# A change to a kernel

A Trainium2 kernel in Tile for eight cores. Each change is traced through the code before it is run; then its result is given, and at the end why.

## The inputs

From the reference program:

~~~python
kernel_name = 'mk_seq_preln_d1_jaxref_r4_509993'
~~~

The reference program's inputs, by name, type and shape, before any split over the cores:

~~~text
L0_attn_x: bfloat16 [4, 1024, 256]
L0_attn_qkv_w: bfloat16 [768, 256]
L0_attn_qkv_b: bfloat16 [768]
L0_attn_proj_w: bfloat16 [256, 256]
L0_attn_proj_b: bfloat16 [256]
L0_ffn_centroids: bfloat16 [8, 256]
L0_ffn_ln_g: bfloat16 [8, 256]
L0_ffn_ln_b: bfloat16 [8, 256]
L0_ffn_w1: bfloat16 [8, 1024, 256]
L0_ffn_b1: bfloat16 [8, 1024]
L0_ffn_w2: bfloat16 [8, 256, 1024]
L0_ffn_b2: bfloat16 [8, 256]
~~~

## The kernel

This version passes the check below. Parts that the changes do not touch are left out, as marked.

~~~python
import contextlib
import numpy as np
import concourse.bass as bass
import concourse.tile as tile
from concourse import mybir
from concourse.kernels.custom_comms.mesh import tile_mesh_allgather_device
from concourse.libnrt import PhysicalAddress, get_dma_mask_from_physical, logical_to_physical_core_id
BF = mybir.dt.bfloat16
F32 = mybir.dt.float32
I16 = mybir.dt.int16
I32 = mybir.dt.int32
ACTF = mybir.ActivationFunctionType
OP = mybir.AluOpType
AX = mybir.AxisListType
P = 128
D = 256
H = 16
S = 1024
Q = 512
E = 8
F = 1024
C = 64
WCOLS = 4360
GROUPS = [list(range(8))]
EPS = 1e-5
PRE = 4
SAFE = 4 * (70 / 72) ** 2
OVN = C + 0.5
SHARD = ("core_a", "core_b", "hbm")
def input_shard_spec():
    return {
        "L0_attn_x": (("core_a", "core_b"), None, None),
        "L0_ffn_w1": (SHARD, None, None),
        "L0_ffn_w2": (SHARD, None, None),
        "L0_ffn_b1": (SHARD, None),
        "L0_ffn_b2": (SHARD, None),
        "L0_ffn_ln_g": (SHARD, None),
        "L0_ffn_ln_b": (SHARD, None),
    }
def _tables():
# ... lines 41 to 51 left out
    csk = np.tile(row, (4, 1))
# ... lines 53 to 75 left out
    off = np.tile(256.0 * np.arange(E), (P, 2))
    hm = (np.arange(P)[:, None] // 32 == np.arange(16)[None, :] % 4).astype(np.float64)
    ioe = np.tile(8.0 - np.arange(E), (P, 2))
    consta = np.concatenate([ident, perm, dup], axis=1).astype(bf)
    constb = np.concatenate([upper, np.ones((P, P)), row0, lsel, off, ioe, hm], axis=1).astype(bf)
    slots = np.tile((np.arange(E)[:, None] * 256 + np.arange(C)[None, :]).reshape(1, -1), (P, 1)).astype(np.int16)
    return dict(csk=csk.astype(bf), capq=capq.astype(bf), consta=consta, constb=constb, slots=slots)
def kernel(tc: tile.TileContext, ins: dict, outs: list) -> None:
    nc = tc.nc
    out = outs[0]
    T = {k: nc.inline_tensor(v, name="tab_" + k) for k, v in _tables().items()}
# ... lines 87 to 90 left out
    with contextlib.ExitStack() as es:
# ... lines 92 to 97 left out
        def sb(shape, dt, name, pool=cp, **kw):
            kw.setdefault("tag", name)
            return pool.tile(shape, dt, name=name, **kw)
        def M(shape=(P, 512), dt=F32):
            return psM.tile(list(shape), dt, name="M")
# ... lines 103 to 105 left out
        nc.vector.memset(zero[:], 0.0)
        mhalf = sb([P, 4], F32, "mhalf")
        nc.vector.memset(mhalf[:], -0.5)
        xk = sb([P, 8, D], BF, "xk")
        xv = x[0].rearrange("(t p) d -> p t d", p=P)
# ... lines 111 to 118 left out
        nc.sync.dma_start(out=bq[:], in_=ins["L0_attn_qkv_b"].rearrange("(t p) -> t p", p=P))
        w1n = sb([P, 8, D], BF, "w1n")
        nc.scalar.dma_start(out=w1n[:], in_=ins["L0_ffn_w1"][0].rearrange("(t p) d -> p t d", p=P))
        gb = sb([2, D], BF, "gb")
        nc.sync.dma_start(out=gb[0:1, :], in_=ins["L0_ffn_ln_g"][:, :])
        nc.sync.dma_start(out=gb[1:2, :], in_=ins["L0_ffn_ln_b"][:, :])
        b1o = sb([8, P], BF, "b1o")
        nc.sync.dma_start(out=b1o[:], in_=ins["L0_ffn_b1"][0].rearrange("(t p) -> t p", p=P))
        csk = sb([P, S], BF, "csk")
        nc.sync.dma_start(out=csk[:, 0:512], in_=T["csk"][:, 0:512])
        capq = sb([P, 64 + Q + 1], BF, "capq")
        nc.sync.dma_start(out=capq[:], in_=T["capq"][bass.ds(par, 1)].rearrange("o p c -> p (o c)"))
        cap, csq = capq[:, 0:64], capq[:, 64:64 + Q]
        nc.sync.dma_start(out=wq[:, 4:6, :], in_=wqv[:, 4:6, :])
        vb = sb([P, D], BF, "vb")
        nc.sync.dma_start(out=vb[:], in_=ins["L0_attn_qkv_b"][512:768].partition_broadcast(P))
        nc.sync.dma_start(out=xk[:, 4:8, :], in_=xv[:, 4:8, :])
        w2n = sb([P, 2, F], BF, "w2n")
        nc.sync.dma_start(out=w2n[:], in_=ins["L0_ffn_w2"][0].rearrange("(t p) d -> p t d", p=P))
        nc.sync.dma_start(out=csk[:, 512:1024], in_=T["csk"][:, 512:1024])
        b2o = sb([P, D], BF, "b2o")
        nc.sync.dma_start(out=b2o[:], in_=ins["L0_ffn_b2"][0].partition_broadcast(P))
        cb = sb([P, 436], BF, "cb")
        nc.sync.dma_start(out=cb[:], in_=T["constb"][:, :])
        upper, ones, row0 = cb[:, 0:128], cb[:, 128:256], cb[:, 256:384]
        lsel, off, ioe = cb[:, 384:388], cb[:, 388:404], cb[:, 404:420]
        pw = sb([P, 2, D], BF, "pw")
        nc.sync.dma_start(out=pw[:], in_=ins["L0_attn_proj_w"].rearrange("(t p) d -> p t d", p=P))
        cen = sb([E, D], BF, "cen")
        nc.sync.dma_start(out=cen[:], in_=ins["L0_ffn_centroids"][:, :])
        xq = sb([P, 4, D], BF, "xq")
        nc.sync.dma_start(
            out=xq[:].unsqueeze(2),
            in_=x[0].rearrange("(t p two) d -> p t two d", t=4, p=P, two=2)[:, :, bass.ds(par, 1), :],
        )
        pb = sb([P, D], BF, "pb")
        nc.sync.dma_start(out=pb[:], in_=ins["L0_attn_proj_b"][:].partition_broadcast(P))
        pbr = sb([2, P], BF, "pbr")
        nc.sync.dma_start(out=pbr[:], in_=ins["L0_attn_proj_b"].rearrange("(t p) -> t p", p=P))
        slots = sb([P, 512], I16, "slots")
        nc.sync.dma_start(out=slots[:], in_=T["slots"][:, :])
        v32 = sb([P, 8, H, 32], BF, "v32")
        xT = sb([P, 2, S], BF, "xT")
        xh = sb([P, 8, D], BF, "xh")
        mv = sb([P, 8, 2], F32, "mv")
        wT = sb([P, 2, 2, 512], BF, "wT")
        bT = sb([P, 6], BF, "bT")
        bias = sb([P, 2, 4], F32, "bias")
        k32 = sb([P, 4, S], BF, "k32")
        q32 = sb([P, 4, Q], BF, "q32")
        q32m = [sb([P, 2, 4, 256], BF, "q32m")]
        wvT = sb([P, 2, D], BF, "wvT")
        mine = sb([P, WCOLS], BF, "mine")
        every = sb([P, 8, WCOLS], BF, "every")
        w1r = sb([P, 2, F], BF, "w1r")
        gbT = sb([P, 2, 2], F32, "gbT")
        lnbT = sb([P, 2], BF, "lnbT")
        b1T = sb([P, 8], F32, "b1T")
        b1p = sb([P, 8], BF, "b1p")
        attnT = sb([P, 2, Q], BF, "attnT")
        an = sb([P, 4, 2, P], BF, "an")
        projT = sb([P, 2, 272], BF, "projT")
        ptd = [sb([P, 2, 512], BF, "ptd%d" % i) for i in range(5)]
        ptx = [sb([P, 2, 512], BF, "ptx%d" % i, tag=t) for i, t in enumerate(("hat", "cep", "fin"))]
        pty = sb([P, 2, 2, 512], BF, "pty", tag="xg")
        ptda = [t[:] for t in ptd + ptx] + [pty[:, 0], pty[:, 1]]
        ptd = [t[:] for t in ptd]
        xqT = sb([P, 2, Q], BF, "xqT")
        cT = sb([P, 2, 16], BF, "cT")
        pbT = sb([P, 2], BF, "pbT")
        mv2 = sb([P, 4, 2], F32, "mv2")
        hat = sb([P, 4, D], BF, "hat")
        base = sb([P, 4, D], F32, "base", tag="xk")
        alpha = sb([P, 4], F32, "alpha")
        oh = sb([P, 4, 8], BF, "oh")
        pos = sb([P, 4], F32, "pos")
        sel = sb([P, 4, 512], BF, "sel", tag="w1n")
        selT = sb([P, 2, 4, 256], BF, "selT", tag="xh")
        xg = sb([P, 2, 2, 512], BF, "xg")
        ysb = sb([P, 2, 4, D], BF, "ysb", tag="w1r")
        cep = sb([P, 4, D], BF, "cep")
        fin = sb([P, 2, 512], BF, "fin")
        allf = sb([P, 8, 2, 512], BF, "allf")
        EN = mybir.EngineType
        def keep(n):
            ps = M()
            for _ in range(n):
                nc.tensor.matmul(out=ps[:], lhsT=zero[:, 0:P], rhs=zero[:, 0:1].to_broadcast([P, 512]), start=True, stop=True)
        def A(kind, shape):
            pool = {"S": psS, "O": psO, "M": psM}[kind]
            return pool.tile(list(shape), F32, name=kind)
        def ln_stats(hf):
            for t in range(4 * hf, 4 * hf + 4):
                st = wk.tile([P, 6], F32, name="st")
                nc.vector.bn_stats(out=st[:], in_=xk[:, t, :])
                nc.vector.bn_aggr(out=mv[:, t, :], in_=st[:])
            r = sb([P, 4], F32, "l1_%d" % hf)
            nc.vector.tensor_scalar(out=r[:], in0=mv[:, 4 * hf:4 * hf + 4, 1], scalar1=EPS, scalar2=None, op0=OP.add)
            nc.gpsimd.tensor_tensor(out=r[:], in0=r[:], in1=mhalf[:], op=OP.pow)
            lnr[hf] = r
        lnr = {}
        def ln_xh(hf):
            r = lnr[hf]
            for tt in range(4):
                t = 4 * hf + tt
                nc.vector.tensor_scalar(out=xh[:, t, :], in0=xk[:, t, :], scalar1=mv[:, t, 0:1],
                                        scalar2=r[:, tt:tt + 1], op0=OP.subtract, op1=OP.mult)
        def ln_T(hf, d):
            ps = M((P, 512), BF)
            for tt in range(4):
                nc.tensor.transpose(out=ps[:, tt * P:(tt + 1) * P], in_=xh[:, 4 * hf + tt, d * P:(d + 1) * P],
                                    identity=ident)
            if d == 1 and hf == 0:
                nc.scalar.copy(out=xT[:, d, hf * 512:(hf + 1) * 512], in_=ps[:])
            else:
                nc.vector.tensor_copy(out=xT[:, d, hf * 512:(hf + 1) * 512], in_=ps[:])
        def qkw(qk):
            ps2 = psS.tile([P, 2, 512], F32, name="S")
            for d in range(2):
                for rt in range(2):
                    nc.tensor.matmul(out=ps2[:, d, rt * 256:(rt + 1) * 256],
                                     lhsT=wq[:, 2 * qk + rt, d * P:(d + 1) * P], rhs=perm, start=True, stop=True)
            nc.scalar.copy(out=wT[:, :, qk, :], in_=ps2[:])
        def qkbias():
            ps = M((P, 6), BF)
            nc.tensor.transpose(out=ps[:], in_=bq[:], identity=ident[0:6, 0:6])
            nc.vector.tensor_copy(out=bT[:], in_=ps[:])
            ps = M((P, 8))
            for qk in range(2):
                for g in range(4):
                    nc.tensor.matmul(out=ps[:, qk * 4 + g:qk * 4 + g + 1], lhsT=perm[:, (g % 2) * P:(g % 2 + 1) * P],
                                     rhs=bT[:, 2 * qk + g // 2:2 * qk + g // 2 + 1], start=True, stop=True)
            nc.vector.tensor_copy(out=bias[:].rearrange("p a b -> p (a b)"), in_=ps[:])
        qtmp = {}
        def do_k(hf, g):
            ps = M()
            for d in range(2):
                nc.tensor.matmul(out=ps[:], lhsT=wT[:, d, 1, g * P:(g + 1) * P],
                                 rhs=xT[:, d, hf * 512:(hf + 1) * 512], start=(d == 0), stop=(d == 1))
            nc.vector.scalar_tensor_tensor(out=k32[:, g, hf * 512:(hf + 1) * 512], in0=ps[:],
                                           scalar=bias[:, 1, g:g + 1], in1=csk[:, hf * 512:(hf + 1) * 512],
                                           op0=OP.add, op1=OP.mult)
        def do_q(hf, g):
            ps = M((P, 2, 256))
            for d in range(2):
                nc.tensor.matmul(out=ps[:, 0, :], lhsT=wT[:, d, 0, g * P:(g + 1) * P],
                                 rhs=xT[:, d, hf * 512:(hf + 1) * 512][:, bass.ds(parq, 256, 2)],
                                 start=(d == 0), stop=(d == 1))
            qt = wk.tile([P, 256], BF, name="qt")
            nc.vector.scalar_tensor_tensor(out=qt[:], in0=ps[:, 0, :], scalar=bias[:, 0, g:g + 1],
                                           in1=csq[:, hf * 256:(hf + 1) * 256], op0=OP.add, op1=OP.mult)
            qtmp[hf, g] = (ps, qt)
        def do_qdup(hf, g):
            ps, qt = qtmp.pop((hf, g))
            nc.tensor.matmul(out=ps[:, 1, :], lhsT=dup, rhs=qt[:], start=True, stop=True)
            if hf == 0 and g >= 2:
                nc.scalar.copy(out=q32[:, g, hf * 256:(hf + 1) * 256], in_=ps[:, 1, :])
            else:
                nc.vector.tensor_copy(out=q32[:, g, hf * 256:(hf + 1) * 256], in_=ps[:, 1, :])
            if hf == 1:
                for j in range(4):
                    eng = nc.vector if g == 0 and j < 2 else nc.gpsimd
                    r = slice(32 * j, 32 * j + 32)
                    eng.tensor_copy(out=q32m[g // 2][r, g % 2, j, :], in_=q32[r, g, 256:512])
        def wv():
            ps = M((P, 2, D), BF)
            for d in range(2):
                for rt in range(2):
                    nc.tensor.transpose(out=ps[:, d, rt * P:(rt + 1) * P], in_=wq[:, 4 + rt, d * P:(d + 1) * P],
                                        identity=ident)
            nc.scalar.copy(out=wvT[:], in_=ps[:])
        def do_v(k2):
            ps = M((P, 2, D))
            for i in range(2):
                kt = 2 * k2 + i
                for d in range(2):
                    nc.tensor.matmul(out=ps[:, i, :], lhsT=xT[:, d, kt * P:(kt + 1) * P], rhs=wvT[:, d, :],
                                     start=(d == 0), stop=(d == 1))
            nc.vector.tensor_tensor(out=v32[:, 2 * k2:2 * k2 + 2, :, 0:16],
                                    in0=ps[:].rearrange("p i (h r) -> p i h r", r=16),
                                    in1=vb[:].rearrange("p (h r) -> p h r", r=16).unsqueeze(1).to_broadcast(
                                        [P, 2, H, 16]), op=OP.add)
        def w_small():
            ps = M((P, 12), BF)
            for d in range(2):
                nc.tensor.transpose(out=ps[:, 2 * d:2 * d + 2], in_=gb[:, d * P:(d + 1) * P], identity=ident[0:2, 0:2])
            nc.tensor.transpose(out=ps[:, 4:12], in_=b1o[:], identity=ident[0:8, 0:8])
            nc.vector.tensor_copy(out=gbT[:].rearrange("p a b -> p (a b)"), in_=ps[:, 0:4])
            nc.vector.tensor_copy(out=lnbT[:], in_=ps[:, 0:4].rearrange("p (a b) -> p a b", b=2)[:, :, 1])
            nc.vector.tensor_copy(out=b1T[:], in_=ps[:, 4:12])
        def do_w(i):
            ps = M((P, 8, P), BF)
            pf = ps[:].rearrange("p a b -> p (a b)")
            if i < 2:
# ... lines 313 to 315 left out
                if i == 0:
                    nc.vector.tensor_scalar(out=mine[:, 0:1024], in0=pf, scalar1=gbT[:, 0, 0:1], scalar2=None,
                                            op0=OP.mult)
                else:
                    nc.gpsimd.tensor_scalar(out=mine[:, 1024:2048], in0=w1r[:, 1, :], scalar1=gbT[:, 1, 0:1],
                                            scalar2=None, op0=OP.mult)
            else:
                for k in range(8):
# ... lines 324 to 329 left out
        def w_bias():
# ... lines 331 to 335 left out
            nc.vector.tensor_tensor(out=b1p[:], in0=ps[:], in1=b1T[:], op=OP.add)
            nc.vector.tensor_scalar(out=mine[:, 4096:4104], in0=b1p[:], scalar1=-1.0, scalar2=None, op0=OP.mult)
            ps = M((P, D))
            for ft in range(8):
# ... lines 340 to 344 left out
        def widths(hf, m):
            res = []
            o = 0
            for kt in (2 * m + 1, 2 * m):
                c0 = max(0, 64 * kt - 256 * hf)
                res.append((kt, c0, 256 - c0, o))
                o += 256 - c0
            return res, o
        stiles = {}
        def do_s(u):
            with tc.high_priority():
                do_s_(u)
        def do_e(u):
            with tc.high_priority():
                do_e_(u)
        def do_s_(u):
# ... lines 361 to 364 left out
            else:
                ps = psS.tile([P, 2, 512], F32, name="S")
# ... lines 367 to 378 left out
        def do_e_(u):
            hf, g, m, pr = u
            res, W = widths(hf, m)
            ps = stiles.pop(u)
            if 2 * m >= 4 * hf:
                ring = ptd if hf else ptda
                pt = ring[len(ptiles_used) % len(ring)]
                ptiles_used.append(u)
                o = 64
            else:
                pt = pp.tile([P, 2, 512], BF, name="pt")
                o = 0
            nc.scalar.activation(out=pt[:, :, o:o + W], in_=ps[:, :, 0:W], func=ACTF.Exp, scale=asc[:])
            if o:
                w1 = res[0][2]
                v = pt[:, :, 64:64 + 2 * w1].rearrange("p j (b c) -> p j b c", b=2)[:, :, :, 0:64]
                eng = nc.vector if pr == 1 or (hf, g, m) == (1, 3, 3) else nc.gpsimd
                eng.tensor_tensor(out=v, in0=v,
                                  in1=cap.unsqueeze(1).unsqueeze(1).to_broadcast([P, 2, 2, 64]), op=OP.mult)
            ptiles[u] = pt
        otiles = {}
        def do_pv(hf, g, m):
            res, W = widths(hf, m)
            if m == 0:
                otiles[hf, g] = psO.tile([P, 512], F32, name="O")
            ob = otiles[hf, g]
            o_ = ob[:, 0:2 * 4 * 17].rearrange("p (q j r) -> p q j r", q=2, j=4)
            if hf == 0:
                nc.tensor.matmul(out=ob[:], lhsT=zero[:, 0:P], rhs=zero[:, 0:1].to_broadcast([P, 512]), start=(m == 0),
                                 stop=False, skip_group_check=True)
            pts = [ptiles.pop((hf, g, m, pr)) for pr in range(2)]
            last = (hf, g, m) == (1, 3, 3)
            for _ in range(last):
# ... lines 412 to 423 left out
        def norm_a(hf, g):
            o_ = otiles.pop((hf, g))[:, 0:2 * 4 * 17].rearrange("p (q j r) -> p q j r", q=2, j=4)
            rl = wk.tile([P, 2, 4], F32, name="rl")
            nc.vector.reciprocal(out=rl[:], in_=o_[:, :, :, 16])
            nc.vector.tensor_tensor(
                out=an[:, 2 * hf:2 * hf + 2, g // 2, (g % 2) * 64:(g % 2) * 64 + 64].rearrange(
                    "p q (j r) -> p q j r", r=16),
                in0=o_[:, :, :, 0:16], in1=rl[:].unsqueeze(3).to_broadcast([P, 2, 4, 16]), op=OP.mult)
        def norm_t(hf, c):
            ps = M((P, 2, P), BF)
            for i in range(2):
                nc.tensor.transpose(out=ps[:, i, :], in_=an[:, 2 * hf + i, c, :], identity=ident)
            nc.vector.tensor_copy(out=attnT[:, c, hf * 256:(hf + 1) * 256], in_=ps[:].rearrange("p a b -> p (a b)"))
        chl = sb([E, 2, D], BF, "chl")
        def prep_0():
            sm = sb([E, 1], F32, "sm")
            nc.scalar.activation(out=chl[:, 1, :], in_=cen[:], func=ACTF.Copy, accum_out=sm[:])
            nc.gpsimd.tensor_scalar(out=sm[:], in0=sm[:], scalar1=1.0 / D, scalar2=None, op0=OP.mult)
            cc_ = sb([E, D], F32, "cc_")
            nc.gpsimd.tensor_scalar(out=cc_[:], in0=cen[:], scalar1=sm[:], scalar2=None, op0=OP.subtract)
            nc.gpsimd.tensor_copy(out=chl[:, 0, :], in_=cc_[:])
            nc.gpsimd.tensor_tensor(out=chl[:, 1, :], in0=cc_[:], in1=chl[:, 0, :], op=OP.subtract)
        def prep_T(dt):
            ps = M((P, 2, P), BF)
            for c in range(2):
                nc.tensor.transpose(out=ps[:, c, :], in_=pw[:, dt, c * P:(c + 1) * P], identity=ident)
            nc.vector.tensor_copy(out=projT[:, :, dt * P:(dt + 1) * P], in_=ps[:])
        def prep_c():
            ps = M((P, 36), BF)
            for d in range(2):
                for i in range(2):
                    nc.tensor.transpose(out=ps[:, d * 16 + i * 8:d * 16 + i * 8 + 8],
                                        in_=chl[:, i, d * P:(d + 1) * P], identity=ident[0:8, 0:8])
            nc.tensor.transpose(out=ps[:, 32:34], in_=pbr[:], identity=ident[0:2, 0:2])
            nc.vector.tensor_copy(out=cT[:].rearrange("p a b -> p (a b)"), in_=ps[:, 0:32])
            nc.vector.tensor_copy(out=pbT[:], in_=ps[:, 32:34])
        def prep_cw():
            ps = M((P, 2, 8))
            for g in range(2):
                for i in range(4):
                    dt, hl = i // 2, i % 2
                    nc.tensor.matmul(out=ps[:, g, :], lhsT=pw[:, dt, g * P:(g + 1) * P],
                                     rhs=cT[:, dt, hl * 8:hl * 8 + 8], start=(i == 0), stop=(i == 3))
            nc.vector.tensor_copy(out=projT[:, :, 256:264], in_=ps[:])
            nc.vector.tensor_tensor(out=projT[:, :, 264:272], in0=ps[:], in1=projT[:, :, 256:264], op=OP.subtract)
        def prep_x(d):
            ps = M((P, 4, P), BF)
            for t in range(4):
                nc.tensor.transpose(out=ps[:, t, :], in_=xq[:, t, d * P:(d + 1) * P], identity=ident)
            nc.vector.tensor_copy(out=xqT[:, d, :], in_=ps[:].rearrange("p a b -> p (a b)"))
        x2t = {}
        aft = {}
        def proj_pre(t, exact=False):
            hf, i = t // 2, t % 2
            if i == 0:
                x2t[hf] = A("S" if exact else "M", (P, 2, 256))
                aft[hf] = A("S" if exact else "M", (P, 5, 8))
                nc.tensor.matmul(out=aft[hf][:, 2:4, :], lhsT=ident, rhs=off.rearrange("p (t e) -> p t e", e=8),
                                 start=True, stop=False, skip_group_check=True)
            ps, af = x2t[hf][:, i, :], aft[hf][:, i, :]
            nc.tensor.matmul(out=ps, lhsT=ident, rhs=xq[:, t, :], start=(i == 0), stop=False, skip_group_check=True)
            nc.tensor.matmul(out=ps, lhsT=row0, rhs=pb[:], start=False, stop=False, skip_group_check=True)
            for d in range(2):
                for k in range(2):
                    nc.tensor.matmul(out=af, lhsT=xqT[:, d, t * P:(t + 1) * P], rhs=cT[:, d, 8 * k:8 * k + 8],
                                     start=False, stop=False, skip_group_check=True)
                for k in range(2):
                    nc.tensor.matmul(out=af, lhsT=pbT[:, d:d + 1].to_broadcast([P, P]),
                                     rhs=cT[:, d, 8 * k:8 * k + 8], start=False, stop=False, skip_group_check=True)
        def proj_g(t, g):
            hf, i = t // 2, t % 2
            a = attnT[:, g, t * P:(t + 1) * P]
            for k in range(2):
                nc.tensor.matmul(out=aft[hf][:, i, :], lhsT=a, rhs=projT[:, g, 256 + 8 * k:264 + 8 * k], start=False,
                                 stop=(g == 1), skip_group_check=True)
            nc.tensor.matmul(out=x2t[hf][:, i, :], lhsT=a, rhs=projT[:, g, 0:256], start=False, stop=(g == 1),
                             skip_group_check=True)
        gt = {}
        iv = ioe.rearrange("p (t e) -> p t e", e=8)
        def gate_a(hf):
            ts = [2 * hf, 2 * hf + 1]
            mx = wk.tile([P, 2], F32, name="mx")
            nc.vector.tensor_reduce(out=mx[:], in_=aft[hf][:, 0:2, :], axis=AX.X, op=OP.max)
            sc = wk.tile([P, 2, 8], F32, name="sc")
            for i, t in enumerate(ts):
                nc.vector.scalar_tensor_tensor(out=sc[:, i, :], in0=aft[hf][:, i, :], scalar=mx[:, i:i + 1],
                                               in1=iv[:, i, :], op0=OP.is_ge, op1=OP.mult)
            fi = wk.tile([P, 2], F32, name="fi")
            nc.vector.tensor_reduce(out=fi[:], in_=sc[:], axis=AX.X, op=OP.max)
            o2 = oh[:, 2 * hf:2 * hf + 2, :]
            nc.vector.tensor_tensor(out=o2, in0=iv, in1=fi[:].unsqueeze(2).to_broadcast([P, 2, 8]), op=OP.is_equal)
            gt[hf] = mx
        def gate_st(hf):
            ts = [2 * hf, 2 * hf + 1]
            sts = []
            for t in ts:
                st = wk.tile([P, 6], F32, name="st")
                nc.vector.bn_stats(out=st[:], in_=x2t[hf][:, t % 2, :])
                sts.append(st)
            for t, st in zip(ts, sts):
                nc.vector.bn_aggr(out=mv2[:, t, :], in_=st[:])
            var = mv2[:, 2 * hf:2 * hf + 2, 1]
            rh = wk.tile([P, 4], F32, name="rh")
            nc.vector.tensor_scalar(out=rh[:, 0:2], in0=var, scalar1=1.0 + EPS, scalar2=EPS * EPS, op0=OP.mult,
                                    op1=OP.add)
            nc.vector.tensor_scalar(out=rh[:, 2:4], in0=var, scalar1=EPS, scalar2=None, op0=OP.add)
            for i in (0, 2):
                nc.gpsimd.tensor_tensor(out=rh[:, i:i + 2], in0=rh[:, i:i + 2], in1=mhalf[:, 0:2], op=OP.pow)
            gt["rh", hf] = rh
        def gate_s(hf):
            rh = gt.pop(("rh", hf))
            nm = wk.tile([P, 2], F32, name="nm")
            nc.gpsimd.tensor_tensor(out=nm[:], in0=mv2[:, 2 * hf:2 * hf + 2, 0], in1=rh[:, 0:2], op=OP.mult)
            nc.gpsimd.tensor_scalar(out=nm[:], in0=nm[:], scalar1=-1.0, scalar2=None, op0=OP.mult)
            rr = rh[:, 2:4]
            mr = wk.tile([P, 2], F32, name="mr")
            nc.gpsimd.tensor_tensor(out=mr[:], in0=mv2[:, 2 * hf:2 * hf + 2, 0], in1=rr, op=OP.mult)
            r1 = wk.tile([P, 2], F32, name="r1")
            nc.gpsimd.tensor_scalar(out=r1[:], in0=rr, scalar1=1.0, scalar2=None, op0=OP.add)
            th = wk.tile([P, 2], F32, name="th")
            nc.gpsimd.tensor_tensor(out=th[:], in0=gt.pop(hf)[:], in1=rr, op=OP.mult)
            gt["rh", hf] = rh, nm
            gt["base", hf] = r1, mr, th
        def gate_rank(hf):
            o2 = oh[:, 2 * hf:2 * hf + 2, :]
            rk = aft[hf][:, 2:4, :]
            nc.tensor.matmul(out=rk, lhsT=upper, rhs=o2, start=False, stop=False, skip_group_check=True)
            nc.tensor.matmul(out=rk[:, 1, :], lhsT=ones, rhs=oh[:, 2 * hf, :], start=False, stop=True,
                             skip_group_check=True)
            gt["rk", hf] = rk
        def gate_sel(hf):
            ts = [2 * hf, 2 * hf + 1]
            o2 = oh[:, 2 * hf:2 * hf + 2, :]
            rk = gt.pop(("rk", hf))
            p8 = wk.tile([P, 2, 8], F32, name="p8")
            nc.vector.tensor_tensor(out=p8[:], in0=rk, in1=o2, op=OP.mult)
            nc.vector.tensor_reduce(out=pos[:, 2 * hf:2 * hf + 2], in_=p8[:], axis=AX.X, op=OP.add)
            for t in ts:
                nc.vector.tensor_scalar(out=sel[:, t, :], in0=slots[:], scalar1=pos[:, t:t + 1], scalar2=None,
                                        op0=OP.is_equal)
        def gate_hat(hf):
            rh, nm = gt.pop(("rh", hf))
            t = 2 * hf
            nc.vector.tensor_scalar(out=hat[:, t, :], in0=x2t[hf][:, t % 2, :], scalar1=mv2[:, t, 0:1],
                                    scalar2=rh[:, 0:1], op0=OP.subtract, op1=OP.mult)
            nc.scalar.activation(out=hat[:, t + 1, :], in_=x2t[hf][:, 1, :], func=ACTF.Identity,
                                 bias=nm[:, 1:2], scale=rh[:, 1:2])
        def gate_base(hf):
            r1, mr, th = gt.pop(("base", hf))
            if hf == 1:
                nc.gpsimd.tensor_scalar(out=mr[:], in0=mr[:], scalar1=-1.0, scalar2=None, op0=OP.mult)
            for i, t in enumerate((2 * hf, 2 * hf + 1)):
                if hf == 1:
                    nc.scalar.activation(out=base[:, t, :], in_=x2t[hf][:, i, :], func=ACTF.Identity,
                                         bias=mr[:, i:i + 1], scale=r1[:, i:i + 1])
                    continue
                nc.vector.tensor_scalar(out=base[:, t, :], in0=x2t[hf][:, i, :], scalar1=r1[:, i:i + 1],
                                        scalar2=mr[:, i:i + 1], op0=OP.mult, op1=OP.subtract)
            nc.scalar.activation(out=th[:], in_=th[:], func=ACTF.Tanh, scale=0.5)
            nc.gpsimd.tensor_scalar(out=alpha[:, 2 * hf:2 * hf + 2], in0=th[:], scalar1=0.5, scalar2=0.5, op0=OP.mult,
                                    op1=OP.add)
        def gate_all(hf):
            gate_st(hf)
            gate_a(hf)
            gate_s(hf)
            gate_rank(hf)
            gate_sel(hf)
            gate_hat(hf)
            gate_base(hf)
        def gather_mm(hf, d, kind="M"):
            ps = A(kind, (P, 512))
            for i in range(2):
                t = 2 * hf + i
                nc.tensor.matmul(out=ps[:], lhsT=hat[:, t, d * P:(d + 1) * P], rhs=sel[:, t, :],
                                 start=(i == 0), stop=(i == 1))
            gt["g", hf, d] = ps
        def gather_ev(hf, d):
            ps = gt.pop(("g", hf, d))
            if hf == 1:
                nc.scalar.copy(out=xg[:, hf, d, :], in_=ps[:])
            else:
                nc.vector.tensor_copy(out=xg[:, hf, d, :], in_=ps[:])
        def gather(hf, d):
            gather_mm(hf, d)
            gather_ev(hf, d)
        def mkselT(hf):
            ps = psM.tile([P, 4, 256], BF, name="M")
            for pr in range(4):
                for i in range(2):
                    nc.tensor.transpose(out=ps[:, pr, i * P:(i + 1) * P],
                                        in_=sel[:, 2 * hf + i, pr * P:(pr + 1) * P], identity=ident)
            if hf == 1:
                nc.scalar.copy(out=selT[:, hf], in_=ps[:])
            else:
                nc.vector.tensor_copy(out=selT[:, hf], in_=ps[:])
        hts = {}
        def ffn1_mm(hf, e, kind="M"):
            ps = A(kind, (P, 8, C))
            for f in range(8):
                for d in range(2):
                    nc.tensor.matmul(out=ps[:, f, :],
                                     lhsT=every[:, e, d * 1024 + f * P:d * 1024 + (f + 1) * P],
                                     rhs=xg[:, hf, d, e * C:(e + 1) * C], start=(d == 0), stop=(d == 1))
            hts[hf, e] = ps
        def ffn1_ev(hf, e):
            ps = hts[hf, e]
            ht = wk.tile([P, 8, C], BF, name="ht", bufs=4)
            nc.vector.tensor_tensor(out=ht[:], in0=ps[:],
                                    in1=every[:, e, 4096:4104].unsqueeze(2).to_broadcast([P, 8, C]), op=OP.max)
            hts[hf, e] = ht
        def ffn1(hf, e, kind="M"):
            ffn1_mm(hf, e, kind)
            ffn1_ev(hf, e)
        def ffn2_mm(hf, pr, kind="M"):
            ps = A(kind, (P, D))
            h2 = [hts.pop((hf, 2 * pr + i)) for i in range(2)]
            for f in range(8):
                for i in range(2):
                    nc.tensor.matmul(out=ps[64 * i:64 * i + 64, :], lhsT=h2[i][:, f, :],
                                     rhs=every[:, 2 * pr + i, 2048 + f * 256:2048 + (f + 1) * 256],
                                     start=(f == 0), stop=(f == 7), skip_group_check=True)
            gt["y", hf, pr] = ps
        def ffn2_ev(hf, pr):
            ps = gt.pop(("y", hf, pr))
            nc.vector.tensor_tensor(out=ysb[:, hf, pr, :], in0=ps[:], in1=cep[:, pr, :], op=OP.add)
        def ffn2(hf, pr, kind="M"):
            ffn2_mm(hf, pr, kind)
            ffn2_ev(hf, pr)
        def mkcep():
            ev = every[:, :, 4104:4360].rearrange("p (r two) d -> p two r d", two=2)
            for i in range(2):
                nc.vector.tensor_copy(out=cep[64 * i:64 * i + 64], in_=ev[64 * i:64 * i + 64, i])
        cps = {}
        def comb_mm(hf, pr):
            if pr == 0:
                cps[hf] = [M((P, D)) for _ in range(2)]
            for i in range(2):
                nc.tensor.matmul(out=cps[hf][i][:], lhsT=selT[:, hf, pr, i * P:(i + 1) * P], rhs=ysb[:, hf, pr, :],
                                 start=(pr == 0), stop=(pr == 3))
        def comb_ev(hf):
            for i in range(2):
                t = 2 * hf + i
                nc.vector.scalar_tensor_tensor(out=fin[:, hf, i * D:(i + 1) * D], in0=cps[hf][i][:],
                                               scalar=alpha[:, t:t + 1], in1=base[:, t, :], op0=OP.mult, op1=OP.add)
        ov = out.rearrange("b (t q two) d -> b q two t d", t=4, q=P, two=2)
        def store(hf, cs):
            for c in cs:
                src = fin[:, hf, :] if c == 0 else allf[:, c, hf, :]
                nc.sync.dma_start(out=ov[c // 2][:, c % 2, 2 * hf:2 * hf + 2, :],
                                  in_=src.rearrange("p (t d) -> p t d", t=2))
# ... lines 674 to 677 left out
        def gram(qk):
# ... lines 679 to 685 left out
            rs = wk.tile([P, 4], F32, name="rs")
            nc.vector.tensor_reduce(out=rs[:], in_=ps[:], axis=AX.X, op=OP.add, apply_absolute_value=True)
            b2 = wk.tile([P, 4], F32, name="b2")
            nc.gpsimd.tensor_tensor(out=b2[:], in0=bias[:, qk, :], in1=bias[:, qk, :], op=OP.mult)
            nc.gpsimd.tensor_tensor(out=rs[:], in0=rs[:], in1=b2[:], op=OP.add)
            nc.vector.tensor_reduce(out=gr[:, qk:qk + 1], in_=rs[:], axis=AX.X, op=OP.max)
        def gram_flag():
            g16 = wk.tile([P, 2], BF, name="g16")
            nc.vector.tensor_copy(out=g16[:], in_=gr[:])
            ps = M((P, 2, P))
            for qk in range(2):
                nc.tensor.matmul(out=ps[:, qk, :], lhsT=g16[:, qk:qk + 1].to_broadcast([P, P]), rhs=ident, start=True,
                                 stop=True)
            m2 = wk.tile([P, 2], F32, name="m2")
            nc.vector.tensor_reduce(out=m2[:], in_=ps[:], axis=AX.X, op=OP.max)
            nc.vector.tensor_tensor(out=atf[:], in0=m2[:, 0:1], in1=m2[:, 1:2], op=OP.mult)
            nc.vector.tensor_scalar(out=asc[:], in0=atf[:], scalar1=SAFE, scalar2=0.25, op0=OP.is_le, op1=OP.mult)
        def check_mm(hf):
            for i in range(2):
                nc.tensor.matmul(out=aft[hf][0:1, 4, :], lhsT=ones[:, 0:1], rhs=oh[:, 2 * hf + i, :], start=False,
                                 stop=(i == 1), skip_group_check=True)
        def check(hf):
            mn = wk.tile([1, 1], F32, name="mn")
            nc.vector.tensor_reduce(out=mn[:], in_=aft[hf][0:1, 4, :], axis=AX.X, op=OP.max)
            fl = wk.tile([1, 2], I32, name="fl")
            nc.gpsimd.tensor_scalar(out=fl[:, 0:1], in0=asc[0:1, :], scalar1=0.125, scalar2=None, op0=OP.is_lt)
            nc.gpsimd.tensor_scalar(out=fl[:, 1:2], in0=mn[:], scalar1=OVN, scalar2=None, op0=OP.is_gt)
            nc.gpsimd.tensor_tensor(out=fl[:, 1:2], in0=fl[:, 0:1], in1=fl[:, 1:2], op=OP.add)
            flags[hf] = fl
        def exact_attn(hf):
            qlim = wk.tile([P, 2], F32, name="qlim", bufs=1)
# ... lines 717 to 719 left out
            hm = wk.tile([P, 16], F32, name="hm", bufs=1)
# ... lines 721 to 727 left out
            qx = wk.tile([P, P], BF, name="qx", bufs=1)
            vx = wk.tile([P, 8, 32], BF, name="vx", bufs=1)
            sm4 = wk.tile([P, 4], F32, name="sm4", bufs=1)
            with tc.For_i(0, 2) as t:
                q0 = t * P + hf * 256
                nc.gpsimd.iota(mk[:], pattern=[[1, S]], base=0, channel_multiplier=0,
                               allow_small_or_imprecise_dtypes=True)
                nc.vector.tensor_scalar(out=mk[:], in0=mk[:], scalar1=qlim[:, bass.ds(t, 1)], scalar2=-4e9,
                                        op0=OP.is_gt, op1=OP.mult)
                with tc.For_i(0, 16) as h:
                    nc.vector.tensor_scalar(out=qx[:].unsqueeze(1), in0=q32[:, bass.ds(h // 4, 1), bass.ds(q0, P)],
                                            scalar1=hm[:, bass.ds(h, 1)], scalar2=None, op0=OP.mult)
                    nc.vector.tensor_copy(out=kx.unsqueeze(1), in_=k32[:, bass.ds(h // 4, 1), :])
                    nc.vector.tensor_copy(out=vx[:].unsqueeze(2), in_=v32[:, :, bass.ds(h, 1), :])
                    ps = psS.tile([P, 2, 512], F32, name="S")
# ... lines 743 to 747 left out
                    nc.vector.tensor_scalar(out=sm4[:, 1:2], in0=sm4[:, 0:1], scalar1=-0.25, scalar2=None,
                                            op0=OP.mult)
                    nc.scalar.activation(out=px[:], in_=sx[:], func=ACTF.Exp, bias=sm4[:, 1:2], scale=0.25)
                    nc.vector.tensor_reduce(out=sm4[:, 2:3], in_=px[:], axis=AX.X, op=OP.add)
                    nc.vector.reciprocal(out=sm4[:, 3:4], in_=sm4[:, 2:3])
                    nc.vector.tensor_scalar(out=px[:], in0=px[:], scalar1=sm4[:, 3:4], scalar2=None, op0=OP.mult)
                    pt_ = psO.tile([P, 8, P], BF, name="O")
                    for kt in range(8):
# ... lines 756 to 762 left out
                pa = psO.tile([P, 2, P], BF, name="O")
# ... lines 764 to 771 left out
        def exact_ffn(hf):
# ... lines 773 to 776 left out
            ps = psO.tile([P, 2, 256], BF, name="O")
# ... lines 778 to 782 left out
            hx = wk.tile([P, 256], BF, name="hx", bufs=1)
            nb = wk.tile([P, 1], F32, name="nb", bufs=1)
            yx = sb([P, 2, D], F32, "yx", tag="w2n")
            ohf = wk.tile([P, 2], F32, name="ohf", bufs=1)
            with tc.For_i(0, E) as e:
# ... lines 788 to 790 left out
                    def ev(o, w):
                        return every[:, bass.ds(e, 1), bass.ds(o, w)].rearrange("p a b -> p (a b)")
# ... lines 793 to 803 left out
                for i in range(2):
                    nc.vector.scalar_tensor_tensor(out=acc[:, i, :], in0=yx[:, i, :], scalar=ohf[:, i:i + 1],
                                                   in1=acc[:, i, :], op0=OP.mult, op1=OP.add)
            for i, t in enumerate(ts):
                o = base[:, t, :] if hf == 0 else fin[:, hf, i * D:(i + 1) * D]
                nc.vector.scalar_tensor_tensor(out=o, in0=acc[:, i, :], scalar=alpha[:, t:t + 1],
                                               in1=base[:, t, :], op0=OP.mult, op1=OP.add)
            if hf == 0:
                nc.vector.memset(alpha[:, ts[0]:ts[0] + 2], 0.0)
        def guard(hf):
            fl = flags.pop(hf)
            ENG = [EN.PE, EN.Activation, EN.DVE, EN.Pool, EN.SP]
            va = nc.values_load(fl[0:1, 1:2], engines=ENG, skip_runtime_bounds_check_because="only compared")
            with tc.If(va > 0):
                vs = nc.values_load(fl[0:1, 0:1], engines=ENG, skip_runtime_bounds_check_because="only compared")
                with tc.If(vs > 0):
                    exact_attn(hf)
                exact_ffn(hf)
# ... lines 822 to 825 left out
        def add(cost, fn, *a, tag=None):
            fq.append((cost, fn, a, tag))
        def run1():
            c, fn, a, tag = fq.popleft()
            fn(*a)
            done.add(tag)
            return c
        def pump(b):
            while fq and b > 0:
                if fq[0][1] is norm_t and fq[0][2] not in ready:
                    break
                if fq[0][1] is mkcep and n < 32:
                    break
                b -= run1()
        def need(tag):
            while tag not in done and fq:
                run1()
# ... lines 843 to 845 left out
        with tc.manual_schedule(engines={EN.PE, EN.Activation, EN.DVE, EN.Pool}):
            nc.scalar.activation(out=warm[:], in_=warm[:], func=ACTF.Exp)
            nc.gpsimd.memset(v32[:], 0.0)
            nc.gpsimd.memset(v32[:, :, :, 16:17], 1.0)
            keep(8)
            qkw(1)
# ... lines 852 to 855 left out
            ln_xh(0)
            gram(1)
            gram(0)
            ln_T(0, 0)
            ln_T(0, 1)
            do_q(0, 0)
            gram_flag()
            do_k(0, 0)
            do_qdup(0, 0)
            do_w(0)
            do_s(units[0])
            do_s(units[1])
            wv()
            do_q(0, 1)
            do_k(0, 1)
            do_qdup(0, 1)
            done.add(("qk", 0, 1))
            do_v(0)
            do_v(1)
            done.add("vA")
            for t_ in ptda:
                nc.gpsimd.memset(t_[:, :, 0:64], 0.0)
            nc.gpsimd.memset(q32m[0][:], 0.0)
            ln_stats(1)
            prep_0()
        with contextlib.nullcontext():
            def gath():
                inc = cc.remote_dma_broadcast_einops(every[:], mine[:], remote_sem=cc.sems[2],
                                                     repeat="R p f -> S p R f")
                cc.wait_inc(cc.sems[2], inc, acquire=[every[:]])
            def q_zero():
                q32m.append(sb([P, 2, 4, 256], BF, "q32n", tag="w2n"))
                nc.gpsimd.memset(q32m[1][:], 0.0)
            def qk(hf, g):
                add(.22, do_q, hf, g)
                add(.45, do_k, hf, g)
                add(.11, do_qdup, hf, g, tag=("qk", hf, g))
            add(.45, do_w, 1)
            qk(0, 2)
            add(.45, do_w, 2)
            add(.45, do_w, 3)
            add(.5, w_bias)
            qk(0, 3)
            add(0., ln_xh, 1)
            add(.0, gath)
            add(.0, q_zero)
            add(.22, ln_T, 1, 0)
            add(.22, ln_T, 1, 1)
            qk(1, 0)
            add(.3, do_v, 2)
            add(.3, do_v, 3, tag="vB")
            qk(1, 1)
            add(.2, norm_t, 0, 0)
            add(.22, prep_T, 0)
            add(.22, prep_T, 1)
            add(.1, prep_c)
            add(.2, prep_x, 0)
            add(.2, prep_x, 1)
            add(.2, norm_t, 0, 1)
            add(.3, prep_cw)
            qk(1, 2)
            for t in range(2):
                add(.3, proj_pre, t)
                for gg in range(2):
                    add(.11, proj_g, t, gg)
            add(.4, gate_a, 0)
            add(.0, gate_st, 0)
            add(.0, gate_s, 0)
            add(.1, gate_rank, 0)
            add(.0, check_mm, 0)
            add(.0, gate_sel, 0)
            add(.0, check, 0)
            add(.0, gate_hat, 0)
            add(.0, gate_base, 0)
            qk(1, 3)
            for d in range(2):
                add(.43, gather, 0, d)
            add(.43, mkselT, 0)
            add(0., mkcep)
            for e in range(PRE):
                add(.53, ffn1, 0, e)
                if e % 2 and e > 2:
                    add(1.1, ffn2, 0, e // 2 - 1)
            pend = []
            def flush(k):
                while len(pend) > k:
                    hf, g, m = pend.pop(0)
                    if hf == 0 and g == 0:
                        need("vA")
                    if hf == 1 and g == 0 and m == 2:
                        need("vB")
                    with tc.high_priority() if (hf, g) == (1, 3) else contextlib.nullcontext():
                        do_pv(hf, g, m)
                    if m == (1 if hf == 0 else 3):
                        norm_a(hf, g)
                        if g % 2:
                            ready.add((hf, g // 2))
                        if hf == 1 and g == 1:
                            fq.insert(min(1, len(fq)), (.2, norm_t, (1, 0), None))
            for n, u in enumerate(units):
                do_e(u)
                if n == 16:
                    flush(0)
                if n + 2 < len(units):
                    v = units[n + 2]
                    if v[2] == 0 and v[3] == 0 and v[:2] != (0, 0):
                        need(("qk", v[0], v[1]))
                    do_s(v)
                if u[3] == 1:
                    pend.append(u[:3])
                    flush(1)
                pump(.35)
            with tc.high_priority():
                flush(0)
            while fq:
                run1()
            for t in (2, 3):
                proj_pre(t)
                proj_g(t, 0)
        with tc.manual_schedule(engines={EN.PE, EN.Activation, EN.DVE, EN.Pool}):
            norm_t(1, 1)
            ps = A("S", (P, 512))
            for _ in range(2):
                nc.tensor.matmul(out=ps[:], lhsT=zero[:, 0:P], rhs=zero[:, 0:1].to_broadcast([P, 512]), start=True,
                                 stop=True)
            guard(0)
            for t in (2, 3):
                proj_g(t, 1)
            gate_st(1)
            ffn1_mm(0, 4, "S")
            gate_a(1)
            gate_rank(1)
            check_mm(1)
            ffn1_mm(0, 5, "S")
            gate_s(1)
            gate_sel(1)
            ffn2_mm(0, 1, "O")
            gate_hat(1)
            gather_mm(1, 0, "M")
            ffn2_ev(0, 1)
            gather_mm(1, 1, "O")
            ffn1_ev(0, 4)
            ffn1_mm(0, 6, "S")
            gather_ev(1, 0)
            gather_ev(1, 1)
            ffn1_mm(1, 0, "M")
            ffn1_ev(0, 5)
            ffn2_mm(0, 2, "O")
            ffn1_mm(0, 7, "S")
            check(1)
            ffn1_ev(1, 0)
            ffn1_ev(0, 6)
            ffn2_ev(0, 2)
            ffn1_mm(1, 1, "S")
            ffn1_ev(0, 7)
            gate_base(1)
            mkselT(1)
            ffn1_ev(1, 1)
            ffn2_mm(0, 3, "O")
            ffn1_mm(1, 2, "S")
            ffn2_ev(0, 3)
            ffn1_ev(1, 2)
            ffn1_mm(1, 3, "S")
            for pr in range(4):
                comb_mm(0, pr)
            ffn1_ev(1, 3)
            comb_ev(0)
            ffn2_mm(1, 0, "O")
            ffn2_ev(1, 0)
            ks = {4: "S", 5: "S", 6: "M", 7: "S"}
            for pr in range(1, 4):
                if pr < 3:
                    for e in (2 * pr + 2, 2 * pr + 3):
                        ffn1(1, e, ks[e])
                ffn2_mm(1, pr, "O")
                comb_mm(1, pr - 1)
                ffn2_ev(1, pr)
            comb_mm(1, 3)
            comb_ev(1)
            guard(1)
        for hf in range(2):
            for arm in tc.SwitchCoreId([EN.Pool, EN.SP], n=128):
                rank = arm.logical % 8
                if rank == 0:
                    store(hf, [0])
                    n = 0
                    for r in range(1, 8):
                        src = logical_to_physical_core_id(arm.logical + r)
                        n += get_dma_mask_from_physical(src, arm.pa.phys).bit_count()
                    cc.wait_inc(cc.sems[hf], n, acquire=[allf[:, :, hf, :]])
                    store(hf, range(1, 8))
                else:
                    dst = logical_to_physical_core_id(arm.logical - rank)
                    pa = PhysicalAddress.from_phys(dst)
                    cc.remote_dma(allf[:, rank, hf, :], fin[:, hf, :], remote_sem=cc.sems[hf], pid=pa.pnc,
                                  routing_id=pa.rid, dma_engine_mask=get_dma_mask_from_physical(arm.pa.phys, dst))
~~~

## The check

Each version is built for the chip and then run in the instruction-level simulator with its race detector on. The run must end, and the outputs must be finite and agree with the reference within bounds. A version can fail by a data race, a semaphore race, a deadlock, NaN or inf, wrong values, a read of memory that it has not written, or a refusal by the build. The simulator fills memory that was never written with NaN and refuses most reads of bytes that still belong to an earlier tile. Tile gives a tile its slot at its first write; tiles of one tag take their slots in the order in which the code first writes them, while other ready work may be reordered; a deadlock over slots is found when the kernel is built.

## Change 1, to the kernel above

~~~diff
--- before.py
+++ after.py
@@ -533,8 +533,8 @@
         def gate_s(hf):
             rh = gt.pop(("rh", hf))
             nm = wk.tile([P, 2], F32, name="nm")
-            nc.gpsimd.tensor_tensor(out=nm[:], in0=mv2[:, 2 * hf:2 * hf + 2, 0], in1=rh[:, 0:2], op=OP.mult)
-            nc.gpsimd.tensor_scalar(out=nm[:], in0=nm[:], scalar1=-1.0, scalar2=None, op0=OP.mult)
+            nc.gpsimd.scalar_tensor_tensor(out=nm[:], in0=mv2[:, 2 * hf:2 * hf + 2, 0], scalar=-1.0, in1=rh[:, 0:2],
+                                           op0=OP.mult, op1=OP.mult)
             rr = rh[:, 2:4]
             mr = wk.tile([P, 2], F32, name="mr")
             nc.gpsimd.tensor_tensor(out=mr[:], in0=mv2[:, 2 * hf:2 * hf + 2, 0], in1=rr, op=OP.mult)
~~~

### Trace

1. There is one hunk, in `gate_s`. Two Pool instructions, a `tensor_tensor` into `nm` and a `tensor_scalar` of `nm` in place by -1.0, become one `nc.gpsimd.scalar_tensor_tensor`. It reads `mv2[:, 2*hf:2*hf+2, 0]` and `rh[:, 0:2]`, takes the immediate -1.0, and writes `nm[:]`. No tag, bank, named semaphore, shape or index moves.

2. Arithmetic. The repeated use in the file fixes the operand order: `in0=ps[:], scalar=bias[...], in1=csk[...], op0=OP.add, op1=OP.mult` in `do_k` means (in0 op0 scalar) op1 in1. The new result is (mean * -1.0) * rh, where the old one was -(mean * rh). A sign flip rounds nothing in fp32, so the two agree bit for bit. For mean 0.3 and rh 2.0 both give -0.6. `mult` followed by `mult` depends on no reversed operand.

3. Shapes. `mv2` is [P, 4, 2] F32, so the slice is [128, 2] with a step of 2 elements: indices 0 and 1 for hf 0, 2 and 3 for hf 1. `rh` is [P, 4], and `rh[:, 0:2]` is [128, 2]. `nm` is [P, 2]. All are F32 and start at partition 0, so the first two dims agree and every start is a multiple of 4 bytes.

4. Memory. Does any operand lie in PSUM, which the Trainium skill's PSUM page forbids to GpSimd? `mv2` comes from `sb`, while `rh` and `nm` come from `wk` with no PSUM operand among the three; `wk` tiles serve elsewhere as `qt`, a matmul `rhs`, which TensorE reads from SBUF. All three are SBUF.

5. Writers before the read. `gate_st` writes `mv2[:, t, :]` by `bn_aggr` on Vector for both tiles t = 2*hf and 2*hf+1. It writes `rh[:, 0:2]` by `tensor_scalar` on Vector and then raises it in place on Pool in the trip i = 0. Then `gt["rh", hf] = rh`. In the queue for hf 0, `gate_st` comes before `gate_s`; for hf 1, `gate_st(1)` stands before `gate_s(1)` in the manual block. All bytes exist under those names.

6. Ordering of the new read after `pow`. The Trainium skill's GPSIMD page warns that consecutive Pool instructions do not synchronise the eight cores when one reads partitions another core wrote. Here each lane reads its own partition, so core k reads what core k wrote. The i = 2 `pow` also stands between. Tile records the read-after-write on `rh` and the dependence on Vector's `mv2`, and generates the required wait for a tracked access. This closes.

7. Removed instruction. Did anything depend on the old in-place step? The next lines compute `mr` from `mv2` and `rr`, not from `nm`. The sole reader is `gate_hat`: `bias=nm[:, 1:2], scale=rh[:, 1:2]` on Scalar. It now depends on the fused write instead of the removed one, through the same tile. No explicit wait belonged to the removed line.

8. Slots. `nm` is still first written ahead of `mr`, `r1` and `th`. The slot order of its tag is unchanged, and its last reader remains `gate_hat`. Nothing new can hold a slot, so no cycle is added. In the manual block Pool's list merely becomes one shorter for hf 1.

9. Engine legality. Does Pool take a `scalar_tensor_tensor`? The file issues this operation elsewhere only through `nc.vector`; on Pool it issues `tensor_tensor`, `tensor_scalar`, `tensor_copy`, `memset` and `iota`. The Trainium skill does not say whether GpSimd has it; its compiler check for the operation concerns SBUF inputs with differing start partitions, and both start at 0 here. An immediate scalar brings no pointer operand. The GPSIMD two-input form is an ordinary port-multiplexed read, and `mult` appears on Pool already. No printed line refuses it, but none proves it either; this remains open as a build risk.

10. Weighing. Values, shapes, memory, writers and slots all close. The riskiest new access is the Pool read of `rh[:, 0:2]` after the in-place `pow`, closed by Tile's dependence on `rh`. The only remaining fault would be a refusal of the operation on Pool, for which there is no positive evidence. A pass is forecast, with that refusal as the main alternative.

Verdict before the run: it passes the check (chance of passing: 60 in 100).

### Result

The version was refused by the build.

~~~text
ValueError: I-1044: Engine Pool is invalid for TensorScalarPtr instruction. Must be DVE. A scalar_tensor_tensor runs only on the Vector engine (DVE), and the compiler refuses the program. Use nc.vector.scalar_tensor_tensor
~~~

## Trying a fix

Step 9 left this open as its build risk. In the message, Pool is the engine of the new `nc.gpsimd.scalar_tensor_tensor` in `gate_s`, TensorScalarPtr is its instruction form, and DVE is the only engine allowed. Every other printed `scalar_tensor_tensor` already uses `nc.vector`.

~~~diff
--- before.py
+++ after.py
@@ -534,5 +534,5 @@
             rh = gt.pop(("rh", hf))
             nm = wk.tile([P, 2], F32, name="nm")
-            nc.gpsimd.scalar_tensor_tensor(out=nm[:], in0=mv2[:, 2 * hf:2 * hf + 2, 0], scalar=-1.0, in1=rh[:, 0:2],
+            nc.vector.scalar_tensor_tensor(out=nm[:], in0=mv2[:, 2 * hf:2 * hf + 2, 0], scalar=-1.0, in1=rh[:, 0:2],
                                            op0=OP.mult, op1=OP.mult)
             rr = rh[:, 2:4]
~~~

The fused operation now runs on Vector, as the message asks. Its three operands are F32 in SBUF and start at partition 0. The new risk is a Vector wait for the Pool `pow` on `rh`; that `pow` needs only the earlier Vector writes of `gate_st`, so no cycle forms. `gate_hat` waits for `nm` on Scalar through Tile. One instruction moves and no tile is added, so a pass is very likely. Chance of passing: 93 in 100.

The patched version passed the check.

The pass confirms that the fused operation builds on Vector and that the run reported no race or deadlock; the patched version was not run on a chip. The patch cures the fault. It gives up Pool as the place of this work: in the manual block, Vector reaches `gate_sel(1)` only after the Pool `pow`. That `pow` does not need "only the earlier Vector writes of `gate_st`": it also reads `mhalf`, set by an earlier Vector `memset`.

## Why change 1 failed

The rule comes from the build's message: a `scalar_tensor_tensor` is accepted on the Vector engine only, so the engine decides, and neither operands nor values do. The kernel before the change was protected because `gate_s` used two instruction kinds on Pool that the build accepts, `tensor_tensor` and a `tensor_scalar` with one immediate.

On a chip. The build refuses this version, so no program exists and nothing reaches a chip.

The trace in hindsight. Step 9 reached the deciding place and left it open: "No printed line refuses it, but none proves it either". Step 10 kept the refusal as the main alternative, but it counted the lack of "positive evidence" towards a pass. It also called the Pool read of `rh[:, 0:2]` the riskiest new access, while the operation's engine decided the run. The printed code had a sign: `do_k`, `do_q`, `gate_a`, `comb_ev` and `exact_ffn` all issue this operation on Vector. That is suggestive, not proof; the rule itself comes from the message.

Step 9's phrase "ordinary port-multiplexed read" assumed that the GPSIMD page's two-input cost account covered this operation; the page gives it for `tensor_tensor`, and a cost account does not show that an engine takes an operation.

The patched version keeps the operands and the arithmetic of steps 2 and 3 and changes the engine alone, so its pass agrees with those steps; a check within bounds does not by itself show the bit-for-bit equality of step 2. The read of `rh` in step 6 is now ordered between Pool and Vector, and the read of `nm` in step 7 between Vector and Scalar; Tile generates both orderings.

To carry over. When a change issues a `scalar_tensor_tensor`, by fusing instructions or by moving one, check its engine first: the build takes it on the Vector engine only, whatever its operands and arithmetic.
